# A change to a kernel

A Trainium2 kernel in raw Bass. Each change is traced through the code before it is run; then its result is given, and at the end why.

## The inputs

From the reference program:

~~~python
kernel_name = 'mk_decoder_postln_d1_seqx_r2_098e56'
~~~

The reference program's inputs, by name, type and shape:

~~~text
x: float32 [4, 1024, 512]
ctx_1024: float32 [4, 1024, 512]
mask_BxSxS2_ik1: int32 [4, 1024, 1024]
L0_attn_Wa: float32 [512, 16]
L0_attn_ba: float32 [16]
L0_attn_We: float32 [512, 16]
L0_attn_be: float32 [16]
L0_attn_Wi: float32 [512, 512]
L0_attn_Wo: float32 [512, 512]
L0_attn_Wv: float32 [512, 512]
L0_attn_Wout: float32 [512, 512]
L0_attn_chi: float32 [16]
L0_attn_beta_p: float32 [16]
L0_attn_iv_p: float32 [16]
L0_attn_ov_p: float32 [16]
L0_xattn_Wq: float32 [512, 512]
L0_xattn_bq: float32 [512]
L0_xattn_Wk: float32 [512, 512]
L0_xattn_bk: float32 [512]
L0_xattn_Wv: float32 [512, 512]
L0_xattn_bv: float32 [512]
L0_xattn_Wo: float32 [512, 512]
L0_xattn_bo: float32 [512]
L0_ffn_sim_matrix: float32 [512, 16]
L0_ffn_gates: float32 [16]
L0_ffn_q_proj: float32 [16, 512, 64]
L0_ffn_k_proj: float32 [16, 512, 64]
L0_ffn_v_proj: float32 [16, 512, 64]
L0_ffn_o_proj: float32 [16, 64, 512]
~~~

## The kernel

This version passes the check below. Parts that the changes do not touch are left out, as marked.

~~~python
import math
from contextlib import ExitStack
import concourse.bass as bass
from concourse import mybir
P = 128
B, S, D, H = 4, 1024, 512, 16
DH = D // H
KT = D // P
TT = S // P
CH = 512
NC_ = S // CH
HALF = TT // NC_
PAIRS = H // 2
VW = DH + 2
EPS = 1e-5
SCALE = DH ** -0.5
MASKED = -57344.0 * 16384.0
ABSENT = -1e8
STACK_DMAS = 6
SLOTS = 3
PRING = 4
ALU = mybir.AluOpType
ACT = mybir.ActivationFunctionType
AX = mybir.AxisListType
# ... lines 25 to 29 left out
def attention_steps(masked):
    smax = lambda p: [("smax", p, h, t, c) for h in range(2) for t in range(TT) for c in range(NC_)]
    steps = [("Q", g, c) for g in range(KT) for c in range(NC_)]
# ... lines 33 to 40 left out
    for n, step in enumerate(rest):
# ... lines 42 to 49 left out
    GAPS = 4
# ... lines 51 to 93 left out
def attention(nc, masked, io):
    steps = attention_steps(masked)
    uses = [s for s in steps if s[0] not in ("st", "pv")]
    PER = len(uses) // 2
# ... lines 98 to 100 left out
    with ctx:
# ... lines 102 to 104 left out
        ctx.enter_context(nc.sbuf_tensor(f"arena{int(masked)}", [P, size], mybir.dt.uint8))
        start = -(-base // 64) * 64
        wide = {F32: 4, F32R: 4, BF16: 2, FP8: 1, I32: 4}
        def sb(name, shape, dt=F32, at=None):
            n = wide[dt]
            for k in shape[1:]:
                n *= k
            if at is None:
                at = start + used[0]
                used[0] += -(-n // 64) * 64
                assert used[0] + 64 <= size, (name, used[0], size)
            t = nc.alloc_sbuf_tensor_at(f"{name}_{int(masked)}", shape, dt, offset=at)
            place[name] = at
            return t
        place = {}
        sem = lambda n: ctx.enter_context(nc.semaphore(f"{n}_{int(masked)}"))
# ... lines 121 to 134 left out
        eye = sb("eye", [P, P])
# ... lines 136 to 155 left out
            ones = sb("ones", [P, 1])
# ... lines 157 to 172 left out
        psum = lambda n, shape: ctx.enter_context(nc.psum_tensor(f"{n}_{int(masked)}", shape, F32))
# ... lines 174 to 180 left out
        work_full = [sem(f"work_full{b}") for b in range(2)]
        work_free = [sem(f"work_free{b}") for b in range(2)]
        stage_full = [sem(f"stage_full{b}") for b in range(2)]
        stage_free = sem("stage_free")
# ... lines 185 to 229 left out
        NCH = len(chunks)
        upto = lambda what: max(n for n, c in enumerate(chunks) if c[0] == what) + 1
        def chunk_parts(what, k):
            if what in ("x", "x2"):
                return x_hi[:, k, :], x_lo[:, k, :]
            w = w1 if what in ("wq", "wv") else w0
            half = lambda part: w[:, part, 2 * k:2 * k + 2, :].rearrange("p k n -> p (k n)")
            return half(0), half(1)
        def wait_full(eng, i, step):
            n = use_no[step]
            eng.wait_ge(work_full[n % 2], i * PER + n // 2 + 1)
            return work[n % 2], work_free[n % 2]
        def alone(eng):
            eng.sem_inc(apart, 1)
        def chunks_of(what):
            return [n for n in range(NCH) if chunks[n][0] == what]
        SHARED = len([c for c in chunks if c[0] in shared])
        def nth_in_slot(n):
            return len([m for m in range(n + 1) if m % 2 == n % 2])
        def wait_place(eng, i, what):
            if what == "wq":
                eng.wait_ge(pv_done, 1 + i * PAIRS * TT)
            else:
                eng.wait_ge(proj_done, 1 + i * 4 + 1)
            eng.wait_ge(chunk_ready, i * NCH + chunks_of(what)[0])
# ... lines 255 to 317 left out
                def max_row(p):
                    sp.wait_ge(mrow_ready, i * PAIRS + p + 1)
                    alone(sp)
                    sp.dma_start(stack[3 * DH:3 * DH + 1, p % SLOTS, 0:2, :].bitcast(F32),
                                 mrow[:, :].bitcast(F32)).then_inc(mrow_in[p % SLOTS], 16)
# ... lines 323 to 343 left out
            def split(raw, hi, lo):
                pool.tensor_scalar(hi, raw, 1.0, 0.0, ALU.mult, ALU.add)
                pool.drain()
                return pool.tensor_tensor(lo, raw, hi.bitcast(F32), ALU.subtract)
# ... lines 348 to 435 left out
        def _(pe):
            pe.wait_ge(setup, 3)
            pe.wait_ge(const_in, 16 * (7 if masked else 27))
            with pe.Fori(0, B) as i:
                def parts(out, hi_l, lo_l, hi_r, lo_r):
                    for k in range(KT):
                        for n, (a, b) in enumerate(((hi_l, hi_r), (hi_l, lo_r), (lo_l, hi_r))):
                            last = pe.matmul(out, a(k), b(k), start=(k == 0 and n == 0),
                                             stop=(k == KT - 1 and n == 2))
                    return last
                def smax_ready(p):
                    s = p % SLOTS
                    pe.wait_ge(stacked[s], (i * len(pair_slots[s]) + pair_slots[s].index(p) + 1) * STACK_DMAS * 16)
                for step in steps:
# ... lines 450 to 493 left out
                    if kind in ("Q", "K"):
                        _, g, c = step
                        w = w1 if kind == "Q" else w0
                        if g == 0 and c == 0:
                            pe.wait_ge(chunk_ready, i * NCH + (upto("wq") if kind == "Q" else
                                                               before_group0))
                        last = parts(bank[:, :], lambda k: w[:, 0, k, g * P:(g + 1) * P],
# ... lines 501 to 503 left out
                    elif kind == "V":
                        t = step[1]
                        if t == 0:
                            pe.wait_ge(chunk_ready, i * NCH + upto("wv"))
                        last = parts(bank[:, :], lambda k: x_hi[:, k, t * P:(t + 1) * P],
                                     lambda k: x_lo[:, k, t * P:(t + 1) * P],
# ... lines 510 to 555 left out
                    elif kind == "RZ":
                        pe.wait_ge(vm_ready, i + 1)
                        pe.wait_ge(chunk_ready, i * NCH + upto("wo"))
                        last = parts(bank[:, :], lambda k: vm[:, 0, k, :], lambda k: vm[:, 1, k, :],
                                     lambda k: w0[:, 0, k, :], lambda k: w0[:, 1, k, :])
                    elif kind == "out":
                        t = step[1]
                        if t == 0:
                            pe.wait_ge(chunk_ready, i * NCH + upto("wo"))
                        pe.wait_ge(ct_split, 1 + i * TT + t + 1)
                        last = parts(bank[:, :], lambda k: qk[:, t % 4, k * P:(k + 1) * P],
# ... lines 567 to 574 left out
                    elif kind == "pad":
                        last = pe.matmul(bank[0:2 * TT, 0:P], mm[:, :], neg_eye[:, :], start=True, stop=True)
                    last.then_inc(work_full[n % 2], 1)
                    if step in (("Q", KT - 1, NC_ - 1), ("K", KT - 1, NC_ - 1), ("V", TT - 1), ("out", TT - 1)):
                        pe.drain().then_inc(proj_done, 1)
# ... lines 580 to 582 left out
        def _(act):
# ... lines 584 to 593 left out
            with act.Fori(0, B) as i:
                def split_hi(what):
                    wait_place(act, i, what)
                    alone(act)
                    for n in chunks_of(what):
                        act.wait_ge(stage_full[n % 2], (i * (NCH // 2) + nth_in_slot(n)) * 16)
                        act.activation(chunk_parts(*chunks[n])[0], stage[:, n % 2, :], ACT.Copy).then_inc(hi_split, 1)
                def load_mask_pieces(src, pieces):
                    for n in pieces:
                        t, c = n // NC_ % TT, n % NC_
                        act.wait_ge(mstage_free, 1 + i * 2 * NC_ * TT + max(n - 1, 0))
                        alone(act)
                        act.dma_start(mstage[:, n % 2, :],
                                      src[bass.ds(i, 1), t * P:(t + 1) * P, c * CH:(c + 1) * CH]
                                      .rearrange("b p s -> (b p) s")).then_inc(mstage_full[n % 2], 16)
                for step in steps:
# ... lines 610 to 614 left out
                    if kind in ("Q", "K"):
# ... lines 616 to 629 left out
                        else:
                            act.activation(dst, bank[:, :], ACT.Copy).then_inc(free, 1)
                    elif kind == "EX":
                        c = step[1]
# ... lines 634 to 636 left out
                    elif kind == "mneg":
                        bank, free = wait_full(act, i, step)
                        p = step[1]
                        if p > 0:
                            s = (p - 1) % SLOTS
                            act.wait_ge(mrow_in[s], (i * len(pair_slots[s]) + pair_slots[s].index(p - 1) + 1) * 16)
                        act.activation(mrow[:, :], bank[0:2 * TT, 0:P], ACT.Copy).then_inc(free, 1)
                        act.drain().then_inc(mrow_ready, 1)
                    elif kind == "apx":
                        bank, free = wait_full(act, i, step)
                        _, p, c = step
                        act.wait_ge(u_ready, 1 + (i * PAIRS + p) * NC_)
                        act.activation(apx[:, c, :], bank[:, :], ACT.Copy).then_inc(free, 1)
                        act.drain().then_inc(apx_ready, 1)
                    elif kind == "RZ":
                        bank, free = wait_full(act, i, step)
                        act.activation(rz[:, :], bank[:, :], ACT.Copy).then_inc(free, 1)
                        act.drain().then_inc(rz_ready, 1)
                    elif kind == "pad":
# ... lines 656 to 666 left out
                    elif kind == "xt":
                        t = step[1]
                        if t == 0:
                            for c in range(NC_):
                                half = slice(c * HALF, (c + 1) * HALF)
                                act.wait_ge(var_ready, i * NC_ + c + 1)
                                act.activation(sd[:, half], tmp[:, half], ACT.Sqrt).then_inc(sd_ready, 1)
                        if t == TT - 1:
                            act.wait_ge(x_ready, i * TT + TT)
# ... lines 676 to 679 left out
                        act.activation(xts[:, :, t * P:(t + 1) * P], bank[:, :].rearrange("p (k n) -> p k n", k=KT),
                                       ACT.Copy).then_inc(free, 1)
                        if t % HALF == HALF - 1:
                            c = t // HALF
# ... lines 684 to 691 left out
        def _(dve):
# ... lines 693 to 729 left out
            with dve.Fori(0, B) as i:
                def take_sums(p):
                    alone(dve)
                    dve.drain()
                    dve.wait_ge(pv_done, 1 + i * PAIRS * TT + (p + 1) * TT)
                    for c in range(NC_):
                        if masked:
                            dve.tensor_copy(u[:, c, :], acc[:, c, :]).then_inc(u_ready, 1)
                        else:
                            dve.wait_ge(apx_ready, (i * PAIRS + p) * NC_ + c + 1)
                            dve.tensor_tensor(u[:, c, :], acc[:, c, :], apx[:, c, :], ALU.mult).then_inc(u_ready, 1)
                def split_lo(what):
                    wait_place(dve, i, what)
                    alone(dve)
                    for j, n in enumerate(chunks_of(what)):
                        hi, lo = chunk_parts(*chunks[n])
                        dve.wait_ge(hi_split, i * SHARED + (len(chunks_of("wq")) if what == "x2" else 0) + j + 1)
                        alone(dve)
                        dve.tensor_tensor(lo, stage[:, n % 2, :], hi.bitcast(F32), ALU.subtract)\
                           .then_inc(stage_free, 1)
                        dve.drain().then_inc(chunk_ready, 1)
                def maxima(p):
                    if p > 0:
                        n = use_no[("mneg", p - 1)]
                        dve.wait_ge(work_full[n % 2], i * PER + n // 2 + 1)
                    alone(dve)
                    dve.drain()
# ... lines 757 to 766 left out
                for step in steps:
# ... lines 768 to 786 left out
                    if kind == "V":
# ... lines 788 to 790 left out
                        if masked:
                            dve.tensor_tensor(v_ext[:, t, :, 0:DH], val,
                                              bv[:, :].rearrange("p (h d) -> p h d", h=H), ALU.add).then_inc(free, 1)
                        else:
                            dve.tensor_tensor(v_ext[:, t, :, 0:DH], val,
                                              gate[:, t, :].unsqueeze(2).to_broadcast([P, H, DH]),
                                              ALU.mult).then_inc(free, 1)
                    elif kind == "EX":
                        bank, free = wait_full(dve, i, step)
                        c = step[1]
                        z = gate_t[0:2 * H, c * CH:(c + 1) * CH]
                        dve.tensor_scalar(z, bank[0:2 * H, :], bsm[:, 0:1], -87.0, ALU.add, ALU.max).then_inc(free, 1)
                        dve.drain().then_inc(gate_sum, 1)
                        dve.wait_ge(gate_exp, i * NC_ + c + 1)
# ... lines 805 to 815 left out
                    elif kind == "smax":
# ... lines 817 to 824 left out
                        else:
                            dve.tensor_reduce(mx[:, p % 2, j:j + 1], bank[:, :], AX.X, ALU.max).then_inc(free, 1)
                        if (h, t, c) == (1, TT - 1, NC_ - 1):
                            maxima(p)
# ... lines 829 to 862 left out
                    elif kind == "out":
                        t = step[1]
                        bank, free = wait_full(dve, i, step)
                        if t == 0:
                            dve.wait_ge(res_in, i * 16 + 16)
                        dve.tensor_tensor(y[:, t, :], bank[:, :], y[:, t, :], ALU.add).then_inc(free, 1)
                        dve.drain()
                        dve.bn_stats(stats[:, :], y[:, t, :])
# ... lines 871 to 873 left out
                        if t == HALF or t == TT - 1:
                            half = slice(c * HALF, (c + 1) * HALF)
                            dve.drain()
                            dve.tensor_scalar(tmp[:, half], mv[:, half, 1], EPS, None, ALU.add).then_inc(var_ready, 1)
                        if t in (HALF + 1, TT - 1):
                            dve.wait_ge(sd_ready, i * NC_ + c + 1)
# ... lines 880 to 887 left out
                            dve.tensor_scalar(sd[:, half], sd[:, half], -0.5, 1.5, ALU.mult, ALU.add)
                            dve.drain()
                            dve.tensor_tensor(rstd[:, half], rstd[:, half], sd[:, half], ALU.mult)
                            dve.drain()
                        if t > HALF:
                            ready = range((t - HALF - 1) * 2, (t - HALF) * 2) if t < TT - 1 else range(HALF, TT)
                            for q in ready:
                                dve.tensor_scalar(y[:, q, :], y[:, q, :], mv[:, q, 0:1], rstd[:, q:q + 1],
                                                  ALU.subtract, ALU.mult).then_inc(x_ready, 1)
E = 16
HD = 64
WIDE = E * HD
FK = WIDE // P
RING = 8
INV = HD ** -0.5
def ffn_steps():
    steps = [("SQ",), ("LT", 0), ("LT", 1), ("LG",)] + [("proj", w, t) for w in range(6) for t in range(TT)]
    steps += [("turn", n) for n in range(TT // 2)]
    halves = lambda qt: range(1 if qt < TT // 2 else 2)
    for n in range(TT + 2):
        if 2 <= n:
            steps += [("mixed_t", n - 2, g) for g in range(2)]
        if n < TT:
            steps += [("score", n, c) for c in halves(n)]
        if 1 <= n <= TT:
            steps += [("prob_t", n - 1, c) for c in halves(n - 1)]
        if 2 <= n:
            steps.append(("out", n - 2))
        if 1 <= n <= TT:
            steps.append(("pv", n - 1))
    while len(steps) % RING:
        steps.append(("pad", len(steps) % RING))
    return steps
def expert_layer(nc, io):
    steps = ffn_steps()
    PER = len(steps) // RING
    use_no = {s: n for n, s in enumerate(steps)}
    ctx = ExitStack()
    with ctx:
# ... lines 927 to 929 left out
        ctx.enter_context(nc.sbuf_tensor("arena_e", [P, size], mybir.dt.uint8))
        def sb(name, shape, dt=F32, at=None):
            n = 4
            for k in shape[1:]:
                n *= k
            if at is None:
                at = start + used[0]
                used[0] += -(-n // 64) * 64
                assert used[0] + 64 <= size, (name, used[0], size)
            place[name] = at
            return nc.alloc_sbuf_tensor_at(f"{name}_e", shape, dt, offset=at)
        place = {}
        sem = lambda n: ctx.enter_context(nc.semaphore(f"{n}_e"))
        w_in = sb("w_in", [P, 6, 2, KT, CH], F32R)
        w_out = sb("w_out", [P, 2, FK, D], F32R)
        x = sb("x", [P, 2, KT, S], F32R)
        prob = sb("prob", [P, 2, S], at=place["x"])
        mixed_t = sb("mixed_t", [P, 2, FK, P], F32R, at=place["x"] + 8 * S)
        prob_t = sb("prob_t", [P, TT, P])
        y = sb("y", [P, TT, D])
        w_stage = sb("w_stage", [P, 2, KT, CH], at=place["y"])
        weighted = sb("weighted", [P, 2, CH])
        mixed = sb("mixed", [P, E, HD], at=place["weighted"])
        lg_t = sb("lg_t", [E, S], at=place["weighted"])
        part = sb("part", [P, HD])
        qkv = sb("qkv", [P, 3, TT, HD])
        q_t = sb("q_t", [HD, S])
        k_t = sb("k_t", [HD, S])
        eye = sb("eye", [P, P])
        causal = sb("causal", [P, P])
        lower = sb("lower", [P, E, E])
        squares = sb("squares", [P, 2, S], at=place["q_t"])
        sim_raw = sb("sim_raw", [P, KT, E])
        sim_sq = sb("sim_sq", [P, KT, E])
        sim = sb("sim", [P, 2, KT, E], F32R)
        ones = sb("ones", [P, P])
        norm = sb("norm", [P, 4, E])
        gates = sb("gates", [P, E])
        lg = sb("lg", [P, TT, E])
        rw = sb("rw", [P, TT, E])
        pick = sb("pick", [P, TT, E])
        beats = sb("beats", [P, TT, E, E], at=place["q_t"])
        small = sb("small", [P, 10, TT])
        nmax = sb("nmax", [P, TT, 2])
# ... lines 974 to 979 left out
        rstd = sb("rstd", [P, TT])
        tmp = sb("tmp", [P, TT])
        bank_of = [ctx.enter_context(nc.psum_tensor(f"work{b}_e", [P, CH], F32)) for b in range(RING)]
        const_in = sem("const_in")
        setup = sem("setup")
        apart = sem("apart")
        norm_sem = sem("norm_sem")
        work_full = [sem(f"work_full{b}") for b in range(RING)]
        work_free = [sem(f"work_free{b}") for b in range(RING)]
        stage_full = [sem(f"stage_full{b}") for b in range(2)]
        stage_free = sem("stage_free")
        w_hi = sem("w_hi")
        w_ready = sem("w_ready")
        x_over = sem("x_over")
        x_raw = sem("x_raw")
        x_hi = sem("x_hi")
        squared = sem("squared")
        squares_used = sem("squares_used")
        scores_done = sem("scores_done")
        sums_in = sem("sums_in")
        lt_ready = sem("lt_ready")
        x_ready = sem("x_ready")
        proj_done = sem("proj_done")
        res_in = sem("res_in")
        roots = sem("roots")
        lg_ready = sem("lg_ready")
        exp_ready = sem("exp_ready")
        qkv_ready = sem("qkv_ready")
        turned_in = sem("turned_in")
        masked_in = sem("masked_in")
        prob_ready = sem("prob_ready")
        prob_t_ready = sem("prob_t_ready")
        mixed_ready = sem("mixed_ready")
        hi_ready = sem("hi_ready")
        lo_ready = sem("lo_ready")
        var_ready = sem("var_ready")
        sd_ready = sem("sd_ready")
        y_ready = sem("y_ready")
        stored = sem("stored")
        w_chunks = [w_in[:, w, :, :, :] for w in range(6)]
        w_chunks += [w_out[:, :, n * KT:(n + 1) * KT, :] for n in range(FK // KT)]
        NW = len(w_chunks)
        halves = lambda qt: range(1 if qt < TT // 2 else 2)
        keys = lambda qt, c: min(CH, (qt + 1) * P - c * CH)
        scored = lambda qt: sum(len(halves(q)) for q in range(qt + 1))
        SC = scored(TT - 1)
        def wait_full(eng, i, step):
            n = use_no[step]
            eng.wait_ge(work_full[n % RING], i * PER + n // RING + 1)
            return bank_of[n % RING], work_free[n % RING]
        def alone(eng):
            eng.sem_inc(apart, 1)
        block = ctx.enter_context(nc.Block("experts"))
        @block.sync
        def _(sp):
            for t, src in ((eye, io["eye"]), (causal, io["causal"])):
                sp.dma_start(t[:, :], src).then_inc(const_in, 16)
            sp.dma_start(lower[:, :, :], io["lower"].partition_broadcast(P)).then_inc(const_in, 16)
            sp.dma_start(gates[:, :], io["gates"].partition_broadcast(P)).then_inc(const_in, 16)
            sp.dma_start(sim_raw[:, :, :], io["sim"].rearrange("(k p) e -> p k e", p=P)).then_inc(const_in, 16)
            def load_x(i):
                sp.dma_start(x[:, 1, :, :].bitcast(F32), io["src_t"][bass.ds(i, 1), :, :]
                             .rearrange("b (k p) s -> p (b k) s", p=P)).then_inc(x_raw, 16)
            def load_res(i):
                sp.dma_start(y[:, :, :], io["res"][bass.ds(i, 1), :, :].rearrange("b (t p) d -> p (b t) d", p=P))\
                  .then_inc(res_in, 16)
            def store(i):
                sp.dma_start(io["out"][bass.ds(i, 1), :, :].rearrange("b (t p) d -> p (b t) d", p=P), y[:, :, :])\
                  .then_inc(stored, 16)
            for n in range(NW):
                if n == 1:
                    load_x(0)
                if n >= 2:
                    sp.wait_ge(stage_free, n - 1)
                if n < 6:
                    src = io[("wq", "wk", "wv")[n // 2]][:, (n % 2) * CH:(n % 2 + 1) * CH]
                else:
                    src = io["wo"][(n - 6) * D:(n - 5) * D, :]
                sp.dma_start(w_stage[:, n % 2, :, :], src.rearrange("(k p) n -> p k n", p=P))\
                  .then_inc(stage_full[n % 2], 16)
            sp.wait_ge(stage_free, NW)
            load_res(0)
            sp.wait_ge(setup, 3)
            with sp.Fori(0, B - 1) as i:
                sp.wait_ge(proj_done, i + 1)
                alone(sp)
                load_x(i + 1)
                sp.wait_ge(y_ready, i * TT + TT)
                alone(sp)
                store(i)
                sp.wait_ge(stored, 1 + (i + 1) * 16)
                alone(sp)
                load_res(i + 1)
            sp.wait_ge(y_ready, B * TT)
            store(B - 1)
            sp.wait_ge(stored, 1 + B * 16)
        @block.gpsimd
        def _(pool):
            for count in (*work_free, x_over, squares_used, scores_done, stored):
                pool.sem_inc(count, 1)
            pool.drain().then_inc(setup, 1)
            pool.wait_ge(setup, 3)
            with pool.Fori(0, B) as i:
                pool.wait_ge(scores_done, 1 + i)
                pool.wait_ge(x_raw, i * 16 + 16)
                alone(pool)
                for k in range(KT):
                    if k >= 2:
                        pool.wait_ge(squares_used, 1 + i * KT + k - 1)
                        alone(pool)
                    raw = x[:, 1, k, :].bitcast(F32)
                    pool.tensor_tensor(squares[:, k % 2, :], raw, raw, ALU.mult).then_inc(squared, 1)
        @block.tensor
        def _(pe):
# ... lines 1094 to 1099 left out
            with pe.Fori(0, B) as i:
                def parts(out, hi_l, lo_l, hi_r, lo_r, tiles=KT):
                    for k in range(tiles):
                        for n, (a, b) in enumerate(((hi_l, hi_r), (hi_l, lo_r), (lo_l, hi_r))):
                            last = pe.matmul(out, a(k), b(k), start=(k == 0 and n == 0),
                                             stop=(k == tiles - 1 and n == 2))
                    return last
                for n, step in enumerate(steps):
                    kind = step[0]
                    bank = bank_of[n % RING]
                    pe.wait_ge(work_free[n % RING], 1 + i * PER + n // RING)
                    if kind == "SQ":
                        for k in range(KT):
                            pe.wait_ge(squared, i * KT + k + 1)
                            alone(pe)
                            for t in range(TT):
                                last = pe.matmul(bank[:, k * TT + t:k * TT + t + 1], squares[:, k % 2, t * P:(t + 1) * P],
                                                 ones[:, 0:1], start=True, stop=True)
                            pe.drain().then_inc(squares_used, 1)
                    elif kind == "LT":
                        c = step[1]
                        pe.wait_ge(x_ready, (i + 1) * KT)
                        last = parts(bank[0:E, :], lambda k: sim[:, 0, k, :], lambda k: sim[:, 1, k, :],
                                     lambda k: x[:, 0, k, c * CH:(c + 1) * CH],
                                     lambda k: x[:, 1, k, c * CH:(c + 1) * CH])
                    elif kind == "LG":
                        pe.wait_ge(lt_ready, i + 1)
                        for t in range(TT):
                            last = pe.matmul(bank[:, t * E:(t + 1) * E], lg_t[:, t * P:(t + 1) * P], eye[0:E, 0:E],
                                             start=True, stop=True)
                    elif kind == "proj":
                        _, w, t = step
                        if t == 0:
                            pe.wait_ge(w_ready, w + 1)
                        last = parts(bank[:, :], lambda k: x[:, 0, k, t * P:(t + 1) * P],
                                     lambda k: x[:, 1, k, t * P:(t + 1) * P],
                                     lambda k: w_in[:, w, 0, k, :], lambda k: w_in[:, w, 1, k, :])
                    elif kind == "turn":
                        if step[1] == 0:
                            pe.wait_ge(qkv_ready, i + 1)
                        alone(pe)
                        for j in range(2):
                            for part_ in range(2):
# ... lines 1143 to 1150 left out
                    elif kind == "prob_t":
                        _, qt, c = step
                        pe.wait_ge(prob_ready, i * SC + scored(qt) - len(halves(qt)) + c + 1)
                        for j in range(keys(qt, c) // P):
                            last = pe.transpose(bank[:, j * P:(j + 1) * P],
# ... lines 1156 to 1169 left out
                    elif kind == "out":
                        qt = step[1]
                        pe.wait_ge(lo_ready, (i * TT + qt + 1) * 2)
                        if qt == 0:
                            pe.wait_ge(w_ready, NW)
                        last = parts(bank[:, :], lambda k: mixed_t[:, 0, k, :], lambda k: mixed_t[:, 1, k, :],
                                     lambda k: w_out[:, 0, k, :], lambda k: w_out[:, 1, k, :], FK)
                    elif kind == "pad":
                        last = pe.matmul(bank[:, 0:P], ones[:, :], eye[:, :], start=True, stop=True)
                    (pe.drain() if kind == "SQ" else last).then_inc(work_full[n % RING], 1)
                    if step == ("proj", 5, TT - 1):
                        pe.drain().then_inc(proj_done, 1)
                    if step == ("score", TT - 1, 1):
                        pe.drain().then_inc(scores_done, 1)
                    if step == ("out", TT - 1):
                        pe.drain().then_inc(x_over, 1)
        @block.scalar
        def _(act):
            act.wait_ge(norm_sem, 3)
            act.activation(norm[:, 1, :], norm[:, 0, :], ACT.Sqrt)
            act.drain()
            act.activation(norm[:, 2, :], gates[:, :], ACT.Exp, scale=-1.0)
            act.drain().then_inc(norm_sem, 1)
            act.wait_ge(setup, 3)
            for n, w in enumerate(w_chunks):
                act.wait_ge(stage_full[n % 2], 16 * (n // 2 + 1))
                act.activation(w[:, 0, :, :], w_stage[:, n % 2, :, :], ACT.Copy).then_inc(w_hi, 1)
            with act.Fori(0, B) as i:
                act.wait_ge(x_over, 1 + i)
                act.wait_ge(x_raw, i * 16 + 16)
                alone(act)
                for k in range(KT):
                    act.activation(x[:, 0, k, :], x[:, 1, k, :].bitcast(F32), ACT.Copy).then_inc(x_hi, 1)
                for step in steps:
                    kind = step[0]
                    if kind == "SQ":
                        act.wait_ge(sums_in, i + 1)
                        act.activation(small[:, 1, :], small[:, 0, :], ACT.Sqrt)
                        act.drain().then_inc(roots, 1)
                    elif kind == "LT":
                        bank, free = wait_full(act, i, step)
                        c = step[1]
                        act.activation(lg_t[:, c * CH:(c + 1) * CH], bank[0:E, :], ACT.Copy).then_inc(free, 1)
                        if c == 1:
                            act.drain().then_inc(lt_ready, 1)
                    elif kind == "LG":
                        act.wait_ge(lg_ready, i + 1)
                        act.activation(pick[:, :, :], pick[:, :, :], ACT.Exp)
                        act.drain().then_inc(exp_ready, 1)
                    elif kind == "turn":
                        n = step[1]
                        bank, free = wait_full(act, i, step)
                        act.activation(q_t[:, 2 * n * P:(2 * n + 2) * P], bank[0:HD, 0:2 * P], ACT.Copy)
                        act.activation(k_t[:, 2 * n * P:(2 * n + 2) * P], bank[0:HD, 2 * P:4 * P], ACT.Copy)\
                           .then_inc(free, 1)
                        if n == TT // 2 - 1:
# ... lines 1226 to 1234 left out
                    elif kind == "prob_t":
                        _, qt, c = step
                        bank, free = wait_full(act, i, step)
                        act.activation(prob_t[:, c * 4:c * 4 + keys(qt, c) // P, :].rearrange("p k n -> p (k n)"),
                                       bank[:, 0:keys(qt, c)], ACT.Copy).then_inc(free, 1)
                        if c == halves(qt)[-1]:
                            act.drain().then_inc(prob_t_ready, 1)
                    elif kind == "mixed_t":
                        _, qt, g = step
                        n = use_no[step]
                        act.wait_ge(work_full[n % RING], i * PER + n // RING + 1)
                        act.activation(mixed_t[:, 0, g * 4:g * 4 + 4, :].rearrange("p k n -> p (k n)"),
                                       bank_of[n % RING][:, :], ACT.Copy)
# ... lines 1248 to 1251 left out
                        act.drain().then_inc(free, 1)
                    if step in (("out", HALF), ("out", TT - 1)):
                        c = step[1] // (TT - 1)
                        half = slice(c * HALF, (c + 1) * HALF)
                        act.wait_ge(var_ready, i * NC_ + c + 1)
                        act.activation(sd[:, half], tmp[:, half], ACT.Sqrt).then_inc(sd_ready, 1)
        @block.vector
        def _(dve):
            dve.memset(ones[:, :], 1.0)
            dve.wait_ge(const_in, 16 * 5)
            dve.tensor_tensor(sim_sq[:, :, :], sim_raw[:, :, :], sim_raw[:, :, :], ALU.mult)
            dve.drain().then_inc(setup, 1)
            dve.engine_nop().then_inc(setup, 1)
            dve.engine_nop().then_inc(norm_sem, 1)
            dve.wait_ge(norm_sem, 2)
            dve.tensor_copy(norm[:, 0, :], bank_of[0][:, 0:E])
            dve.tensor_scalar(gates[:, :], gates[:, :], -87.0, None, ALU.max)
            dve.drain().then_inc(norm_sem, 1)
            dve.wait_ge(norm_sem, 4)
            def better_root(out, sq, root, hold):
                dve.tensor_scalar(root, root, 1e-12, None, ALU.max)
                dve.drain()
                dve.reciprocal(hold, root)
                dve.drain()
                dve.tensor_tensor(hold, hold, sq, ALU.mult)
                dve.drain()
                dve.tensor_tensor(hold, hold, root, ALU.add)
                dve.drain()
                dve.tensor_scalar(out, hold, 0.5, 1e-12, ALU.mult, ALU.max)
                dve.drain()
            better_root(norm[:, 1, :], norm[:, 0, :], norm[:, 1, :], norm[:, 3, :])
            dve.reciprocal(norm[:, 1, :], norm[:, 1, :])
            dve.drain()
            dve.tensor_tensor(sim_sq[:, :, :], sim_raw[:, :, :], norm[:, 1, :].unsqueeze(1).to_broadcast([P, KT, E]),
                              ALU.mult)
            dve.tensor_scalar(norm[:, 2, :], norm[:, 2, :], 1.0, None, ALU.add)
            dve.drain()
            dve.reciprocal(gates[:, :], norm[:, 2, :])
            dve.tensor_copy(sim[:, 0, :, :], sim_sq[:, :, :])
            dve.drain()
            dve.tensor_tensor(sim[:, 1, :, :], sim_sq[:, :, :], sim[:, 0, :, :].bitcast(F32), ALU.subtract)
            dve.drain().then_inc(norm_sem, 1)
            for n, w in enumerate(w_chunks):
                dve.wait_ge(w_hi, n + 1)
                dve.tensor_tensor(w[:, 1, :, :], w_stage[:, n % 2, :, :], w[:, 0, :, :].bitcast(F32), ALU.subtract)\
                   .then_inc(stage_free, 1)
                dve.drain().then_inc(w_ready, 1)
            with dve.Fori(0, B) as i:
                for k in range(KT):
                    dve.wait_ge(x_hi, i * KT + k + 1)
                    dve.wait_ge(squared, i * KT + k + 1)
                    alone(dve)
                    lo = x[:, 1, k, :]
                    dve.tensor_tensor(lo, lo.bitcast(F32), x[:, 0, k, :].bitcast(F32), ALU.subtract)
                    dve.drain().then_inc(x_ready, 1)
                for step in steps:
                    kind = step[0]
                    if kind == "SQ":
                        bank, free = wait_full(dve, i, step)
                        dve.tensor_reduce(small[:, 0, :], bank[:, 0:KT * TT].rearrange("p (k t) -> p t k", k=KT), AX.X,
                                          ALU.add).then_inc(free, 1)
                        dve.drain().then_inc(sums_in, 1)
                    elif kind == "LG":
                        bank, free = wait_full(dve, i, step)
                        dve.wait_ge(roots, i + 1)
                        alone(dve)
                        better_root(small[:, 1, :], small[:, 0, :], small[:, 1, :], small[:, 2, :])
                        dve.reciprocal(small[:, 1, :], small[:, 1, :])
                        dve.drain()
                        dve.tensor_tensor(lg[:, :, :], bank[:, 0:TT * E].rearrange("p (t e) -> p t e", t=TT),
                                          small[:, 1, :].unsqueeze(2).to_broadcast([P, TT, E]), ALU.mult)\
                           .then_inc(free, 1)
                        dve.drain()
                        dve.tensor_tensor(lg[:, :, :], lg[:, :, :], gates[:, :].unsqueeze(1).to_broadcast([P, TT, E]),
                                          ALU.subtract)
                        dve.drain()
                        for t in range(TT):
                            me = lg[:, t, :].unsqueeze(2).to_broadcast([P, E, E])
                            other = lg[:, t, :].unsqueeze(1).to_broadcast([P, E, E])
# ... lines 1331 to 1424 left out
                    elif kind == "mixed_t":
# ... lines 1426 to 1429 left out
                        dve.tensor_tensor(dst(1), bank_of[n % RING][:, :], dst(0).bitcast(F32), ALU.subtract)\
                           .then_inc(work_free[n % RING], 1)
                        dve.drain().then_inc(lo_ready, 1)
                    elif kind == "out":
                        t = step[1]
                        bank, free = wait_full(dve, i, step)
                        if t == 0:
                            dve.wait_ge(res_in, i * 16 + 16)
                            alone(dve)
                        dve.tensor_tensor(y[:, t, :], bank[:, :], y[:, t, :], ALU.add).then_inc(free, 1)
                        dve.drain()
                        dve.bn_stats(stats[:, :], y[:, t, :])
# ... lines 1442 to 1444 left out
                        if t == HALF or t == TT - 1:
                            half = slice(c * HALF, (c + 1) * HALF)
                            dve.drain()
                            dve.tensor_scalar(tmp[:, half], mv[:, half, 1], EPS, None, ALU.add).then_inc(var_ready, 1)
                        if t in (HALF + 1, TT - 1):
                            dve.wait_ge(sd_ready, i * NC_ + c + 1)
# ... lines 1451 to 1462 left out
                        if t > HALF:
                            ready = range((t - HALF - 1) * 2, (t - HALF) * 2) if t < TT - 1 else range(HALF, TT)
                            for q in ready:
                                dve.tensor_scalar(y[:, q, :], y[:, q, :], mv[:, q, 0:1], rstd[:, q:q + 1],
                                                  ALU.subtract, ALU.mult).then_inc(y_ready, 1)
def constants():
    import numpy as np
    eye = np.eye(P, dtype=np.float32)
# ... lines 1471 to 1486 left out
def turned(a, axes):
    import numpy as np
    return np.ascontiguousarray(np.transpose(a, axes))
def program(nc, ins, out):
    scratch = lambda name, shape: nc.dram_tensor(name, shape, F32).ap()
# ... lines 1492 to 1495 left out
        wv=ins["L0_attn_Wv"], wo=ins["L0_attn_Wout"], wo_swapped=ins["Wout_swapped"],
# ... lines 1497 to 1507 left out
        wk=ins["k_proj_t"], wv=ins["v_proj_t"], wo=ins["o_proj"], out=out, eye=ins["eye"],
        causal=ins["causal"], lower=ins["lower"]))
def kernel(**inputs):
# ... lines 1511 to 1530 left out
    ins = {name: nc.dram_tensor(name, a.shape, mybir.dt.from_np(a.dtype), kind="ExternalInput").ap()
           for name, a in arrays.items()}
    out = nc.dram_tensor("out", (B, S, D), F32, kind="ExternalOutput").ap()
# ... lines 1534 to 1537 left out
~~~

## The check

Each version is built for the chip and then run in the instruction-level simulator with its race detector on. The run must end, and the outputs must be finite and agree with the reference within bounds. A version can fail by a data race, a semaphore race, a deadlock, NaN or inf, wrong values, a read of memory that it has not written, or a refusal by the build. The simulator fills memory that was never written with NaN and refuses most reads of bytes that still belong to an earlier tile. The race detector takes semaphore waits and drains, with what follows from them, as order. Queue order serves between TensorE's matmuls and transposes, except in the row-tile case below; on another engine it does not order a compute instruction's write after an earlier compute instruction's read, whatever the distance. It also counts as data races, when nothing orders them, two engines on one PSUM bank and 32-partition quadrant, reads included; two matmuls from different row tiles of one tiling mode into one bank and quadrant; and two Pool instructions in which different Q7 cores both read or both write the same 16 partitions, the cores being counted from each operand's start partition. A wait on an engine's compute instruction covers its earlier compute instructions. Most reads of SBUF or PSUM bytes last written under another tensor's name are refused, padding included.

## Change 1, to the kernel above

~~~diff
--- before.py
+++ after.py
@@ -894,6 +894,8 @@
                             for q in ready:
                                 dve.tensor_scalar(y[:, q, :], y[:, q, :], mv[:, q, 0:1], rstd[:, q:q + 1],
                                                   ALU.subtract, ALU.mult).then_inc(x_ready, 1)
+SUM = 32
+WS, WK = 4, 2
 E = 16
 HD = 64
 WIDE = E * HD
@@ -901,20 +903,20 @@
 RING = 8
 INV = HD ** -0.5
 def ffn_steps():
-    steps = [("SQ",), ("LT", 0), ("LT", 1), ("LG",)] + [("proj", w, t) for w in range(6) for t in range(TT)]
+    steps = [("SQ", 0), ("SQ", 1), ("LT", 0), ("LT", 1), ("LG",)] + [("proj", w, t) for w in range(6) for t in range(TT)]
     steps += [("turn", n) for n in range(TT // 2)]
     halves = lambda qt: range(1 if qt < TT // 2 else 2)
     for n in range(TT + 2):
         if 2 <= n:
             steps += [("mixed_t", n - 2, g) for g in range(2)]
+        if 1 <= n <= TT:
+            steps += [("prob_t", n - 1, c) for c in halves(n - 1)]
         if n < TT:
             steps += [("score", n, c) for c in halves(n)]
         if 1 <= n <= TT:
-            steps += [("prob_t", n - 1, c) for c in halves(n - 1)]
+            steps.append(("pv", n - 1))
         if 2 <= n:
             steps.append(("out", n - 2))
-        if 1 <= n <= TT:
-            steps.append(("pv", n - 1))
     while len(steps) % RING:
         steps.append(("pad", len(steps) % RING))
     return steps
@@ -947,10 +949,10 @@
         mixed_t = sb("mixed_t", [P, 2, FK, P], F32R, at=place["x"] + 8 * S)
         prob_t = sb("prob_t", [P, TT, P])
         y = sb("y", [P, TT, D])
-        w_stage = sb("w_stage", [P, 2, KT, CH], at=place["y"])
+        w_stage = sb("w_stage", [P, WS, WK, CH], at=place["y"])
         weighted = sb("weighted", [P, 2, CH])
         mixed = sb("mixed", [P, E, HD], at=place["weighted"])
-        lg_t = sb("lg_t", [E, S], at=place["weighted"])
+        lg_t = sb("lg_t", [SUM + 1, S], at=place["weighted"])
         part = sb("part", [P, HD])
         qkv = sb("qkv", [P, 3, TT, HD])
         q_t = sb("q_t", [HD, S])
@@ -961,7 +963,7 @@
         squares = sb("squares", [P, 2, S], at=place["q_t"])
         sim_raw = sb("sim_raw", [P, KT, E])
         sim_sq = sb("sim_sq", [P, KT, E])
-        sim = sb("sim", [P, 2, KT, E], F32R)
+        sim = sb("sim", [P, 2, KT, SUM], F32R)
         ones = sb("ones", [P, P])
         norm = sb("norm", [P, 4, E])
         gates = sb("gates", [P, E])
@@ -986,7 +988,7 @@
         norm_sem = sem("norm_sem")
         work_full = [sem(f"work_full{b}") for b in range(RING)]
         work_free = [sem(f"work_free{b}") for b in range(RING)]
-        stage_full = [sem(f"stage_full{b}") for b in range(2)]
+        stage_full = [sem(f"stage_full{b}") for b in range(WS)]
         stage_free = sem("stage_free")
         w_hi = sem("w_hi")
         w_ready = sem("w_ready")
@@ -1016,13 +1018,15 @@
         sd_ready = sem("sd_ready")
         y_ready = sem("y_ready")
         stored = sem("stored")
-        w_chunks = [w_in[:, w, :, :, :] for w in range(6)]
-        w_chunks += [w_out[:, :, n * KT:(n + 1) * KT, :] for n in range(FK // KT)]
+        w_chunks = [w_in[:, w, :, k:k + WK, :] for w in range(6) for k in range(0, KT, WK)]
+        w_chunks += [w_out[:, :, k:k + WK, :] for k in range(0, FK, WK)]
         NW = len(w_chunks)
         halves = lambda qt: range(1 if qt < TT // 2 else 2)
         keys = lambda qt, c: min(CH, (qt + 1) * P - c * CH)
         scored = lambda qt: sum(len(halves(q)) for q in range(qt + 1))
         SC = scored(TT - 1)
+        def turned_logits(bank):
+            return bank[:, 0:TT * (SUM + 1)].rearrange("p (t e) -> p t e", t=TT)
         def wait_full(eng, i, step):
             n = use_no[step]
             eng.wait_ge(work_full[n % RING], i * PER + n // RING + 1)
@@ -1047,16 +1051,18 @@
                 sp.dma_start(io["out"][bass.ds(i, 1), :, :].rearrange("b (t p) d -> p (b t) d", p=P), y[:, :, :])\
                   .then_inc(stored, 16)
             for n in range(NW):
-                if n == 1:
+                if n == WS:
                     load_x(0)
-                if n >= 2:
-                    sp.wait_ge(stage_free, n - 1)
-                if n < 6:
-                    src = io[("wq", "wk", "wv")[n // 2]][:, (n % 2) * CH:(n % 2 + 1) * CH]
+                if n >= WS:
+                    sp.wait_ge(stage_free, n - WS + 1)
+                w, k = n // (KT // WK), n % (KT // WK) * WK
+                if w < 6:
+                    src = io[("wq", "wk", "wv")[w // 2]][k * P:(k + WK) * P, (w % 2) * CH:(w % 2 + 1) * CH]
                 else:
-                    src = io["wo"][(n - 6) * D:(n - 5) * D, :]
-                sp.dma_start(w_stage[:, n % 2, :, :], src.rearrange("(k p) n -> p k n", p=P))\
-                  .then_inc(stage_full[n % 2], 16)
+                    k = (n - 6 * KT // WK) * WK
+                    src = io["wo"][k * P:(k + WK) * P, :]
+                sp.dma_start(w_stage[:, n % WS, :, :], src.rearrange("(k p) n -> p k n", p=P))\
+                  .then_inc(stage_full[n % WS], 16)
             sp.wait_ge(stage_free, NW)
             load_res(0)
             sp.wait_ge(setup, 3)
@@ -1108,29 +1114,33 @@
                     kind = step[0]
                     bank = bank_of[n % RING]
                     pe.wait_ge(work_free[n % RING], 1 + i * PER + n // RING)
-                    if kind == "SQ":
+                    if step == ("SQ", 1):
                         for k in range(KT):
                             pe.wait_ge(squared, i * KT + k + 1)
                             alone(pe)
-                            for t in range(TT):
-                                last = pe.matmul(bank[:, k * TT + t:k * TT + t + 1], squares[:, k % 2, t * P:(t + 1) * P],
-                                                 ones[:, 0:1], start=True, stop=True)
+                            for c in range(NC_):
+                                last = pe.matmul(bank_of[n - 1 + c][SUM:SUM + 32, :], ones[:, 0:32],
+                                                 squares[:, k % 2, c * CH:(c + 1) * CH],
+                                                 start=(k == 0), stop=(k == KT - 1), skip_group_check=True)
                             pe.drain().then_inc(squares_used, 1)
+                        pe.drain().then_inc(work_full[n - 1], 1)
+                    elif kind == "SQ":
+                        continue
                     elif kind == "LT":
                         c = step[1]
                         pe.wait_ge(x_ready, (i + 1) * KT)
-                        last = parts(bank[0:E, :], lambda k: sim[:, 0, k, :], lambda k: sim[:, 1, k, :],
+                        last = parts(bank[0:SUM, :], lambda k: sim[:, 0, k, :], lambda k: sim[:, 1, k, :],
                                      lambda k: x[:, 0, k, c * CH:(c + 1) * CH],
                                      lambda k: x[:, 1, k, c * CH:(c + 1) * CH])
                     elif kind == "LG":
                         pe.wait_ge(lt_ready, i + 1)
                         for t in range(TT):
-                            last = pe.matmul(bank[:, t * E:(t + 1) * E], lg_t[:, t * P:(t + 1) * P], eye[0:E, 0:E],
-                                             start=True, stop=True)
+                            last = pe.matmul(bank[:, t * (SUM + 1):(t + 1) * (SUM + 1)], lg_t[:, t * P:(t + 1) * P],
+                                             eye[0:SUM + 1, 0:SUM + 1], start=True, stop=True)
                     elif kind == "proj":
                         _, w, t = step
                         if t == 0:
-                            pe.wait_ge(w_ready, w + 1)
+                            pe.wait_ge(w_ready, (w + 1) * KT // WK)
                         last = parts(bank[:, :], lambda k: x[:, 0, k, t * P:(t + 1) * P],
                                      lambda k: x[:, 1, k, t * P:(t + 1) * P],
                                      lambda k: w_in[:, w, 0, k, :], lambda k: w_in[:, w, 1, k, :])
@@ -1176,7 +1186,7 @@
                                      lambda k: w_out[:, 0, k, :], lambda k: w_out[:, 1, k, :], FK)
                     elif kind == "pad":
                         last = pe.matmul(bank[:, 0:P], ones[:, :], eye[:, :], start=True, stop=True)
-                    (pe.drain() if kind == "SQ" else last).then_inc(work_full[n % RING], 1)
+                    last.then_inc(work_full[n % RING], 1)
                     if step == ("proj", 5, TT - 1):
                         pe.drain().then_inc(proj_done, 1)
                     if step == ("score", TT - 1, 1):
@@ -1192,8 +1202,8 @@
             act.drain().then_inc(norm_sem, 1)
             act.wait_ge(setup, 3)
             for n, w in enumerate(w_chunks):
-                act.wait_ge(stage_full[n % 2], 16 * (n // 2 + 1))
-                act.activation(w[:, 0, :, :], w_stage[:, n % 2, :, :], ACT.Copy).then_inc(w_hi, 1)
+                act.wait_ge(stage_full[n % WS], 16 * (n // WS + 1))
+                act.activation(w[:, 0, :, :], w_stage[:, n % WS, :, :], ACT.Copy).then_inc(w_hi, 1)
             with act.Fori(0, B) as i:
                 act.wait_ge(x_over, 1 + i)
                 act.wait_ge(x_raw, i * 16 + 16)
@@ -1203,16 +1213,20 @@
                 for step in steps:
                     kind = step[0]
                     if kind == "SQ":
+                        bank, free = wait_full(act, i, step)
+                        c = step[1]
+                        act.activation(lg_t[SUM:SUM + 1, c * CH:(c + 1) * CH], bank[SUM:SUM + 1, :],
+                                       ACT.Copy).then_inc(free, 1)
+                    elif kind == "LT":
+                        bank, free = wait_full(act, i, step)
+                        c = step[1]
+                        act.activation(lg_t[0:SUM, c * CH:(c + 1) * CH], bank[0:SUM, :], ACT.Copy).then_inc(free, 1)
+                        if c == 1:
+                            act.drain().then_inc(lt_ready, 1)
+                    elif kind == "LG":
                         act.wait_ge(sums_in, i + 1)
                         act.activation(small[:, 1, :], small[:, 0, :], ACT.Sqrt)
                         act.drain().then_inc(roots, 1)
-                    elif kind == "LT":
-                        bank, free = wait_full(act, i, step)
-                        c = step[1]
-                        act.activation(lg_t[:, c * CH:(c + 1) * CH], bank[0:E, :], ACT.Copy).then_inc(free, 1)
-                        if c == 1:
-                            act.drain().then_inc(lt_ready, 1)
-                    elif kind == "LG":
                         act.wait_ge(lg_ready, i + 1)
                         act.activation(pick[:, :, :], pick[:, :, :], ACT.Exp)
                         act.drain().then_inc(exp_ready, 1)
@@ -1258,6 +1272,7 @@
         @block.vector
         def _(dve):
             dve.memset(ones[:, :], 1.0)
+            dve.memset(sim[:, :, :, :].bitcast(F32), 0.0)
             dve.wait_ge(const_in, 16 * 5)
             dve.tensor_tensor(sim_sq[:, :, :], sim_raw[:, :, :], sim_raw[:, :, :], ALU.mult)
             dve.drain().then_inc(setup, 1)
@@ -1287,13 +1302,13 @@
             dve.tensor_scalar(norm[:, 2, :], norm[:, 2, :], 1.0, None, ALU.add)
             dve.drain()
             dve.reciprocal(gates[:, :], norm[:, 2, :])
-            dve.tensor_copy(sim[:, 0, :, :], sim_sq[:, :, :])
+            dve.tensor_copy(sim[:, 0, :, 0:E], sim_sq[:, :, :])
             dve.drain()
-            dve.tensor_tensor(sim[:, 1, :, :], sim_sq[:, :, :], sim[:, 0, :, :].bitcast(F32), ALU.subtract)
+            dve.tensor_tensor(sim[:, 1, :, 0:E], sim_sq[:, :, :], sim[:, 0, :, 0:E].bitcast(F32), ALU.subtract)
             dve.drain().then_inc(norm_sem, 1)
             for n, w in enumerate(w_chunks):
                 dve.wait_ge(w_hi, n + 1)
-                dve.tensor_tensor(w[:, 1, :, :], w_stage[:, n % 2, :, :], w[:, 0, :, :].bitcast(F32), ALU.subtract)\
+                dve.tensor_tensor(w[:, 1, :, :], w_stage[:, n % WS, :, :], w[:, 0, :, :].bitcast(F32), ALU.subtract)\
                    .then_inc(stage_free, 1)
                 dve.drain().then_inc(w_ready, 1)
             with dve.Fori(0, B) as i:
@@ -1306,19 +1321,16 @@
                     dve.drain().then_inc(x_ready, 1)
                 for step in steps:
                     kind = step[0]
-                    if kind == "SQ":
+                    if kind == "LG":
                         bank, free = wait_full(dve, i, step)
-                        dve.tensor_reduce(small[:, 0, :], bank[:, 0:KT * TT].rearrange("p (k t) -> p t k", k=KT), AX.X,
-                                          ALU.add).then_inc(free, 1)
+                        dve.tensor_copy(small[:, 0, :], turned_logits(bank)[:, :, SUM])
                         dve.drain().then_inc(sums_in, 1)
-                    elif kind == "LG":
-                        bank, free = wait_full(dve, i, step)
                         dve.wait_ge(roots, i + 1)
                         alone(dve)
                         better_root(small[:, 1, :], small[:, 0, :], small[:, 1, :], small[:, 2, :])
                         dve.reciprocal(small[:, 1, :], small[:, 1, :])
                         dve.drain()
-                        dve.tensor_tensor(lg[:, :, :], bank[:, 0:TT * E].rearrange("p (t e) -> p t e", t=TT),
+                        dve.tensor_tensor(lg[:, :, :], turned_logits(bank)[:, :, 0:E],
                                           small[:, 1, :].unsqueeze(2).to_broadcast([P, TT, E]), ALU.mult)\
                            .then_inc(free, 1)
                         dve.drain()
~~~

### Trace

1. The hunks in order.
- Constants `SUM = 32`, `WS, WK = 4, 2`.
- `ffn_steps`: two SQ steps; `prob_t` moves before `score`, `pv` before `out`.
- `w_stage` becomes [P,4,2,CH] on `y`; `lg_t` becomes [33,S] on `weighted`.
- `sim` becomes [P,2,KT,32].
- `stage_full` has 4 semaphores.
- `w_chunks` has 16 chunks; new view `turned_logits`.
- SP weight loop: 4 slots, new row ranges, `load_x(0)` at n=4.
- PE: SQ accumulates into banks 0 and 1, partitions 32:64; LT has 32 rows; LG has 33 columns per tile; new `w_ready` count.
- PE: SQ signals `work_full` through `last`.
- ACT: staging indices.
- ACT: SQ copy into `lg_t` row 32; Sqrt moves into LG.
- DVE: memset of `sim`.
- DVE: `sim[..., 0:E]` writes, staging index.
- DVE: SQ block removed, sums read from the LG bank.

2. Step count. Old: 4+48+4+16+12+12+8+8 = 112, no pad. New: 113, padded with ("pad",1..7) to 120, PER = 15. Who frees a pad bank? PE writes `bank[:, 0:P]` from `ones` and `eye` and increments `work_full`. The ACT chain ends in `act.drain().then_inc(free, 1)` after `mixed_t`, whose branch defines no `free`. The head of that last branch (1248 to 1251) is left out, so the printed lines neither confirm nor break it.

3. Weight staging. NW = 12+4 = 16. `w_stage` is 4·2·512·4 = 16384 bytes, equal to `y` (8·512·4).
- n=0: wq rows 0:256, columns 0:512, to `w_in[:,0,:,0:2]`.
- n=3: w=1, k=2, wq rows 256:512, columns 512:1024.
- n=12: k=0. n=15: k=6, wo rows 768:1024, to `w_out[:,:,6:8]`.
Is a slot overwritten early? At n=4 SP waits `stage_free` ≥ 1 (chunk 0, slot 0); at n=15 it waits ≥ 12 (chunk 11, slot 3). That increment sits on the DVE subtract, which follows `w_hi` n+1, so both readers have finished. ACT waits 16·(n//4+1) per slot, with one DMA in flight per semaphore. `load_res(0)` still follows `stage_free` ≥ 16.

4. `w_ready`. Weight 0 waits (1·4)//2 = 2, weight 5 waits 12, `out` waits NW = 16. Each count covers all chunks of the weight.

5. SQ on PE. At n=0 the `work_free[0]` wait is issued before `continue`; at n=1 the `work_free[1]` wait follows. Both banks are therefore free before the first matmul. On trip 1 bank 0 waits 1+15 = 16: one initial count plus 15 frees, the last from step 112, ("out",7), on DVE. Operands: `ones[:,0:32]` F32, K=128, moving 512 columns, output at partition 32, which the Trainium skill, TensorE: Matmul & The Clock Gate, gives as a legal column tile. Do the interleaved groups clear each other? c=0 goes to bank 0 and c=1 to bank 1, each with `start` at k=0 only. The Trainium skill, PSUM — Partial Sum Buffer, limits the clear to the bank of the output, so each sum keeps all four k. The `squared` and `squares_used` counts are unchanged.

6. SQ signals. `work_full[0]` rises on the drain after k=3; `work_full[1]` rises on the final matmul (k=3, c=1), the last writer of bank 1. Each rises once per use of its bank, 15 times per trip, so ACT's wait i·15+1 is exact. ACT is the only reader of these banks in this use and frees each with its copy from partition 32.

7. `lg_t` under its own name. Rows 0:32 come from the LT copies (c=0,1), row 32 from the SQ copies; all 33×1024 elements are written before the drain that raises `lt_ready`. The size stays 4096 bytes per partition, that of `weighted`. Can the SQ copy hit the previous trip's `mixed`? ACT begins each trip with `act.wait_ge(x_over, 1 + i)`, raised by the PE drain after ("out",7), which comes after every `mixed_t` step. On trip 0 those bytes have no earlier user in the expert layer. Later DVE work on `weighted` follows its LG `wait_full`, by which point PE has finished reading `lg_t`.

8. `sim`. Columns 16:32 get 0.0 from the memset. `dve.drain().then_inc(setup, 1)` lies between it and the later writes to columns 0:16. Its neighbours touch `ones` and `sim_sq` only. LT then writes all of `bank[0:32]`, rows 16:32 being finite zeros. Whether the build accepts an F32 view as the writer of float32r matmul operand bytes, the Trainium skill does not say; no printed line shows a refusal.

9. LG. Per t: K=33, M=128, N=33, all F32, starting at partition 0, so one row tile. Columns t·33 onward reach 264 ≤ 512. `start=True` on each clears bits and leaves earlier columns intact. Column 32 of tile t is the token's sum of squares, columns 0:16 the logits. DVE reads exactly these through `turned_logits`, and is the bank's only reader; `free` is on the second read.

10. Moved Sqrt and removed DVE block. The removed block carried one bank wait and `sums_in`; ACT now frees those banks, and `sums_in` rises once per trip in LG. Chain: ACT `lt_ready` → PE LG → DVE copy, drain, `sums_in` → ACT Sqrt, drain, `roots` → DVE `better_root` → `lg_ready` → ACT Exp. Every producer is earlier in its own queue, so there is no cycle. ACT's write of `small[:,1,:]` follows a DVE drain that covers earlier DVE reads.

11. Reordered tail. Round n=6: mixed_t(4), prob_t(5), score(6), pv(5), out(4).
- prob_t(5) waits `prob_ready` from score(5), round 5.
- ACT writes `prob_t` for tile 5 after its bank fills, later on PE than pv(4).
- pv(5) fills after mixed_t(4) on PE, so a `wait_full` on it covers the reads of `mixed`; that DVE branch is left out.
- ACT rewrites `mixed_t` for tile 5 in round 7 after a `work_full` that follows out(4).
- ACT's `var_ready` wait at ("out",4) needs PE out(4), behind pv(5), whose `prob_t_ready` ACT has already raised. DVE's `sd_ready` wait comes a round later.
Rounds 0, 1, 8 and 9 are subsets of this order, and the counts depend on qt, not on position.

12. Space. Printed tensors: 98304+32768+32768+4096+16384+4096+256+6144+4096+4096+512+512+1024+256+256+1024+512+256+64+1536+320+64+64+64 = 209472 bytes, 512 more than before. About 208 KiB leaves about 3,400 for lines 974 to 979. `size` is left out, so the assert cannot be evaluated.

13. Weighing. No printed line gives a fault. Open points, by when they would be met: a build refusal (the F32 memset of float32r `sim`, or 512 more bytes), then the pad branch that now runs for the first time. The riskiest new access is ACT's write of `lg_t` row 32 over `mixed`, closed by `act.wait_ge(x_over, 1 + i)`; its read by PE is closed by `pe.wait_ge(lt_ready, i + 1)`. The version is expected to pass.

Verdict before the run: it passes the check (chance of passing: 64 in 100).

### Result

The version passed the check.

## Why change 1 passed

A near version read memory that it had not written, or went out of bounds:

~~~text
RuntimeError: Attempt to read data for sbuf tensor lg_t_e_12481 (id: 89) accessed memory that's potentially conflicting with
  - weighted_e_12479 (line 942, 
~~~

From that version to this one (the hunks that bear on the fault; 2 others are left out):

~~~diff
--- before.py
+++ after.py
@@ -964,5 +964,5 @@
         sim_raw = sb("sim_raw", [P, KT, E])
         sim_sq = sb("sim_sq", [P, KT, E])
-        sim = sb("sim", [P, 2, KT, E], F32R)
+        sim = sb("sim", [P, 2, KT, SUM], F32R)
         ones = sb("ones", [P, P])
         norm = sb("norm", [P, 4, E])
@@ -1129,5 +1130,5 @@
                         c = step[1]
                         pe.wait_ge(x_ready, (i + 1) * KT)
-                        last = parts(bank[0:E, :], lambda k: sim[:, 0, k, :], lambda k: sim[:, 1, k, :],
+                        last = parts(bank[0:SUM, :], lambda k: sim[:, 0, k, :], lambda k: sim[:, 1, k, :],
                                      lambda k: x[:, 0, k, c * CH:(c + 1) * CH],
                                      lambda k: x[:, 1, k, c * CH:(c + 1) * CH])
@@ -1220,10 +1221,10 @@
                         bank, free = wait_full(act, i, step)
                         c = step[1]
-                        act.activation(lg_t[0:E, c * CH:(c + 1) * CH], bank[0:E, :], ACT.Copy).then_inc(free, 1)
+                        act.activation(lg_t[0:SUM, c * CH:(c + 1) * CH], bank[0:SUM, :], ACT.Copy).then_inc(free, 1)
                         if c == 1:
                             act.drain().then_inc(lt_ready, 1)
                     elif kind == "LG":
-                        bank, free = wait_full(act, i, step)
-                        act.activation(small[:, 1, :], turned_logits(bank)[:, :, SUM], ACT.Sqrt)
+                        act.wait_ge(sums_in, i + 1)
+                        act.activation(small[:, 1, :], small[:, 0, :], ACT.Sqrt)
                         act.drain().then_inc(roots, 1)
                         act.wait_ge(lg_ready, i + 1)
@@ -1272,5 +1273,5 @@
         def _(dve):
             dve.memset(ones[:, :], 1.0)
-            dve.memset(weighted[:, :, :], 0.0)
+            dve.memset(sim[:, :, :, :].bitcast(F32), 0.0)
             dve.wait_ge(const_in, 16 * 5)
             dve.tensor_tensor(sim_sq[:, :, :], sim_raw[:, :, :], sim_raw[:, :, :], ALU.mult)
@@ -1302,7 +1303,7 @@
             dve.drain()
             dve.reciprocal(gates[:, :], norm[:, 2, :])
-            dve.tensor_copy(sim[:, 0, :, :], sim_sq[:, :, :])
+            dve.tensor_copy(sim[:, 0, :, 0:E], sim_sq[:, :, :])
             dve.drain()
-            dve.tensor_tensor(sim[:, 1, :, :], sim_sq[:, :, :], sim[:, 0, :, :].bitcast(F32), ALU.subtract)
+            dve.tensor_tensor(sim[:, 1, :, 0:E], sim_sq[:, :, :], sim[:, 0, :, 0:E].bitcast(F32), ALU.subtract)
             dve.drain().then_inc(norm_sem, 1)
             for n, w in enumerate(w_chunks):
~~~

The LG matmul reads `lg_t[:, t * P:(t + 1) * P]` over all 33 partitions, and `lg_t` lies on the bytes of `weighted`. The rule, from the check's description, is that most reads of SBUF or PSUM bytes last written under another tensor's name are refused, padding included.

The near version copied only `lg_t[0:E, ...]` and row 32, and filled rows 16:32 by `dve.memset(weighted[:, :, :], 0.0)`. Those bytes were last written as `weighted`, and the message names that pair: `lg_t_e_12481` against `weighted_e_12479`. The reader is likely the first LG matmul; the message does not name it. The memset stands before the loop, so on later trips rows 16:32 would hold data left by `mixed` or `weighted` (not run).

This version puts the padding into the operand. `sim` has `SUM` columns, `dve.memset(sim[:, :, :, :].bitcast(F32), 0.0)` zeroes columns 16:32, and the later writes touch `0:E` only. LT fills `bank[0:SUM, :]`, and `act.activation(lg_t[0:SUM, c * CH:(c + 1) * CH], bank[0:SUM, :], ACT.Copy)` writes rows 0:32 under the name `lg_t` on every trip. With row 32 from the SQ copies, all 33×1024 elements are written before the drain that raises `lt_ready`.

In the kernel before the change, `lg_t` had `E` rows and the LT copies wrote all of them.

On a chip. No chip run of this version is shown, and a pass in the simulator leaves that open.

The trace in hindsight. One detail of step 8 is false and harmless: the memset's neighbours do not touch `ones` and `sim_sq` only, since the multiply into `sim_sq` also reads `sim_raw`; neither neighbour touches `sim`. Step 7 decided it: rows 0:32 and row 32 of `lg_t` are written under that name before `lt_ready`; step 8 supplied the zeros. The recount confirms 113 steps padded to 120, PER = 15, 16 chunks and 209472 bytes. The result settles three doubts: the build accepts the F32 memset of `sim`, the 512 added bytes fit, and the pad steps are freed. Step 2 (pad branch), step 11 (the DVE pv branch) and step 12 (`size`) rested on left-out lines and said so. Step 13 ranked the write over `mixed` as riskiest; the near version broke on rows 16:32.

To carry over. When a tensor placed on another tensor's bytes gains rows and a matmul reads all of them, check that every row, padding included, is written under the reader's tensor name on every trip. A one-time memset under the other name does not count.
